# A change to a kernel

A Trainium2 kernel in raw Bass. Each change is traced through the code before it is run; then its result is given, and at the end why.

## The inputs

The reference program's inputs, by name, type and shape:

~~~text
x: float32 [8, 128, 128]
cond_1024: float32 [8, 128]
ctx_768: float32 [8, 128, 96]
L0_xcond_ln1_w: float32 [128]
L0_xcond_ln1_b: float32 [128]
L0_xcond_g1_w: float32 [128, 128]
L0_xcond_g1_b: float32 [128]
L0_xcond_b1_w: float32 [128, 128]
L0_xcond_b1_b: float32 [128]
L0_xcond_ln2_w: float32 [128]
L0_xcond_ln2_b: float32 [128]
L0_xcond_g2_w: float32 [128, 128]
L0_xcond_g2_b: float32 [128]
L0_xcond_b2_w: float32 [128, 128]
L0_xcond_b2_b: float32 [128]
L0_xcond_sa_wq: float32 [128, 1024]
L0_xcond_sa_wkv: float32 [128, 2048]
L0_xcond_sa_wo: float32 [1024, 128]
L0_xcond_sa_bo: float32 [128]
L0_xcond_ca_lnc_w: float32 [96]
L0_xcond_ca_lnc_b: float32 [96]
L0_xcond_ca_wq: float32 [128, 1024]
L0_xcond_ca_wkv: float32 [96, 2048]
L0_xcond_ca_wo: float32 [1024, 128]
L0_xcond_ca_bo: float32 [128]
L0_xcond_ff_w1: float32 [128, 512]
L0_xcond_ff_b1: float32 [512]
L0_xcond_ff_w2: float32 [512, 128]
L0_xcond_ff_b2: float32 [128]
L1_xcond_W_ada: float32 [128, 768]
L1_xcond_b_ada: float32 [768]
L1_xcond_W_qkv: float32 [128, 384]
L1_xcond_b_qkv: float32 [384]
L1_xcond_W_proj: float32 [128, 128]
L1_xcond_b_proj: float32 [128]
L1_xcond_W_ctx: float32 [96, 128]
L1_xcond_b_ctx: float32 [128]
L1_xcond_W_q: float32 [128, 128]
L1_xcond_W_k: float32 [128, 128]
L1_xcond_W_v: float32 [128, 128]
L1_xcond_W_out: float32 [128, 128]
L1_xcond_b_out: float32 [128]
L1_xcond_W_fc1: float32 [128, 512]
L1_xcond_b_fc1: float32 [512]
L1_xcond_W_fc2: float32 [512, 128]
L1_xcond_b_fc2: float32 [128]
~~~

## The kernel

This version passes the check below. Parts that the changes do not touch are left out, as marked.

~~~python
from contextlib import ExitStack
import numpy as np
import concourse.bass as bass
from concourse import mybir
F32 = mybir.dt.float32
BF16 = mybir.dt.bfloat16
ALU = mybir.AluOpType
ACT = mybir.ActivationFunctionType
AX = mybir.AxisListType
P = 128
B = 8
HALF = B // 2
BANK = HALF * P
DC = 96
H = 16
DH0 = 64
DH1 = 8
FF = 4
RUN = H // 2
RUNS = 4
ITEMS = RUNS * RUN
GROUPS = 4
SLOTS = H // GROUPS
GR = P // GROUPS
VW = 32
EPS0, EPS1 = 1e-5, 1e-6
VECS = ["g1_b", "b1_b", "g2_b", "b2_b", "ada1", "ada0", "ada3", "ada2", "ada5", "ada4", "ln1_w", "ln1_b", "ln2_w", "ln2_b",
        "lnc_w", "lnc_b", "b_q", "b_k", "b_v", "b_ctx"] + [f"ffb{c}" for c in range(FF)] + [f"fcb{c}" for c in range(FF)]
COL = {name: i for i, name in enumerate(VECS)}
ROWS = {name: i for i, name in enumerate(["sa_bo", "ca_bo", "ff_b2", "b_proj", "b_out", "b_fc2"])}
SQ = {name: i for i, name in enumerate(["q", "k", "v", "proj", "cq", "ck", "cv", "out", "ctx"])}
IDENT = 0
MASK = P
COND = MASK + SLOTS
VEC = COND + B
NFIRST = VEC + len(VECS)
COS = [NFIRST, NFIRST + P]
SIN = [NFIRST + 2 * P, NFIRST + 3 * P]
NSMALL = NFIRST + 4 * P
NMOD = 10
MOD_STAGES = [(0, 2), (2, NMOD)]
MODS = [0, 0, 2, 4, 6, 8]
SPLIT_XN = [[1, 2, 3, 4, 5], [1, 2, 3, 4]]
SPLIT_H = [[0, 1, 2, 3], [0, 1, 2, 3, 5]]
def place(s):
    return s // (2 * RUN), s // RUN % 2, s % RUN
def copied_by_act(s):
    return s < RUN or s % RUN in (0, 2, 4)
def swaps(m):
    return (m + 1) // 2
def build(nc, small_in, x_in, ctx_in, ctxT_in, wqkv_in, wswap_in, wmod_in, wsq_in, wff_in, row_in, out):
    es = ExitStack()
    with es:
        def sb(name, shape, dt=F32):
            return es.enter_context(nc.sbuf_tensor(name, shape, dt))
        def sem(name):
            return es.enter_context(nc.semaphore(name))
        def pair(name):
            return [sem(f"{name}{i}") for i in range(2)]
# ... lines 60 to 111 left out
        bank = [es.enter_context(nc.psum_tensor(f"bank{i}", [P, BANK], F32)) for i in range(8)]
        S, T, X, Y, O, W = bank[0:2], bank[2:4], bank[4], bank[5], bank[6], bank[7]
        SB = [S[0], S[1], X]
# ... lines 115 to 119 left out
        def vcol(name, n=P):
            return small[0:n, VEC + COL[name]:VEC + COL[name] + 1]
        def four(ap):
            return ap.rearrange("p (u t) -> p u t", u=HALF)
        def bcols(u):
            return slice(u * P, (u + 1) * P)
        def batches(half):
            return slice(HALF * half, HALF * (half + 1))
        def score_bank(s, hh):
            return SB[(2 * s + hh) % 3] if s < RUN else SB4[2 * (s % 2) + hh]
        def value_slots(half, hh):
            lanes = vst[:, half, :].rearrange("p (n w) -> p n w", w=2 * VW)
            return lanes[:, :, 48 * hh:48 * hh + DH1]
# ... lines 133 to 159 left out
        PROJ = [("ctx1", 0), ("ctx1", 1), ("ck", 0), ("ck", 1), ("cv", 0), ("cv", 1), ("q", 0), ("k", 0),
                ("q", 1), ("k", 1), ("cq", 0), ("cq", 1)]
        PROJ_BANK = [O, O, O, O, O, O, X, Y, Y, W, S[1], S[1]]
        AT = {what: i for i, what in enumerate(PROJ)}
        PROJ_SLOT = {9: 0, 10: 1, 17: 2, 18: 3, 25: 4, 26: 5}
        MLPS = {(0, 0): 0, (0, 1): 1, (1, 0): 2, (1, 1): 3}
# ... lines 166 to 168 left out
            def load_x(half):
                sp.dma_start(x[:, batches(half), :], x_in[batches(half), :, :].rearrange("b t d -> t b d")).then_inc(
                    ld_x[half], 16)
            def swap(m):
                for f in range(2):
                    sp.wait_ge(raw_out[f], m)
                    if m >= 2:
                        sp.wait_ge(roped[f], m - 1)
                    for e in range(2):
                        sp.dma_start(swp[e:P:2, m % 2, f, :], raw[1 - e:P:2, m % 2, f, :]).then_inc(swapped[f][m % 2], 16)
            def load(dst, src, done):
                sp.dma_start(dst, src).then_inc(done, 16)
# ... lines 181 to 212 left out
            def store(first, end):
                sp.dma_start(out[first:end, :, :].rearrange("b t d -> t b d"), x[:, first:end, :]).then_inc(stored, 16)
# ... lines 215 to 222 left out
            def inv_std(half, k):
                pool.wait_ge(ln_mv[half], k + 1)
                nc.gpsimd.tensor_tensor(rstd[:, half, :], vare[:, half, :], neg_half[:, 0:HALF], ALU.pow).then_inc(
                    ln_rstd[half], 1)
            def normalise_first(half, k):
                pool.wait_ge(ln_rstd[half], k + 1)
                for u in range(2):
                    last = nc.gpsimd.tensor_scalar(xn[:, HALF * half + u, :], x[:, HALF * half + u, :], mv[:, half, u, 0:1],
                                                   rstd[:, half, u:u + 1], ALU.subtract, ALU.mult)
                last.then_inc(ln_xn[half], 1)
            def context_inv_std(half):
                pool.wait_ge(ctx_mv, half + 1)
                nc.gpsimd.tensor_tensor(rstd_c[:, batches(half)], vare_c[:, batches(half)], neg_half[:, 0:HALF],
                                        ALU.pow).then_inc(ctx_rstd, 1)
            def clear_values(c0, c1):
                pool.memset(vst[:, :, :].rearrange("p a c -> p (a c)")[:, c0 * BANK:c1 * BANK], 0.0).then_inc(padded, 1)
            def ones_among_values():
                pool.wait_ge(padded, 3)
                lanes = vst[:, :, :].rearrange("p a (n w) -> p (a n) w", w=2 * VW)
                pool.memset(lanes[:, :, DH1:DH1 + 49:48], 1.0).then_inc(padded, 1)
            def rope_sine(m, f):
                pool.wait_ge(swapped[f][m % 2], 32 * swaps(m))
                nc.gpsimd.tensor_tensor(four(swp[:, m % 2, f, :]), four(swp[:, m % 2, f, :]), sin[f], ALU.mult).then_inc(
                    rope_sin[f], 1)
            def split_rows():
                pool.wait_ge(ld_rows, 16)
                src, done = rows, 0
                for j in range(3):
                    nc.gpsimd.tensor_copy(parts[:, j, :], src[:, :]).then_inc(row_part, 1)
                    done += 1
                    pool.wait_ge(row_part, done)
                    if j < 2:
                        nc.gpsimd.tensor_tensor(rest[:, :], src[:, :], parts[:, j, :], ALU.subtract).then_inc(row_part, 1)
                        done += 1
                        pool.wait_ge(row_part, done)
                        src = rest
            def mask_keys(a, half, j):
                pool.wait_ge(proj_out, AT["ck" if a else "k", half] + 1)
                if a:
                    for hh in range(2):
                        pool.wait_ge(scores1[hh], RUN * half + 2 * j + 2)
                ins = nc.gpsimd.tensor_scalar(km[:, half, j, :], k1[:, a, half, :], small[:, MASK + j:MASK + j + 1], None,
                                              ALU.mult)
                ins.then_inc(km_rest[half] if j else km_first[half], 1)
            def stage_values(half):
                pool.wait_ge(pv1, RUN * half + RUN)
                src = cv[:, half, :].rearrange("p (n h d) -> p n h d", h=2, d=DH1)
                for hh in range(2):
                    ins = nc.gpsimd.tensor_copy(value_slots(half, hh), src[:, :, hh, :])
                ins.then_inc(vst_out[half], 1)
            def l0_slot(s):
                if 0 <= s < ITEMS - 2:
                    pool.wait_ge(scores[0], s + 1)
                if 1 <= s + 1 < ITEMS - 1:
                    rope_sine(s + 1, 0)
                    rope_sine(s + 1, 1)
                background0(s)
# ... lines 280 to 325 left out
        def _(act):
            def load(dst, src, done):
                act.dma_start(dst, src).then_inc(done, 16)
            def load_wqkv(n):
                load(wqkv[:, n, :], wqkv_in[:, n, :], ld_wqkv[n])
            def load_table(i, func):
                nc.scalar.activation(primer[:, i:i + 1], small[:, 0:1], func)
            def scale_shift(k, half, src, first=0, end=HALF):
                act.wait_ge(ln_T[half], k + 1)
                if src is O:
                    act.wait_ge(ln_h_dve[half], SPLIT_H[half].index(k) + 1)
                act.wait_ge(mod_done, 1 if k < 2 else 2)
                j = MODS[k]
                for u in range(first, 2 if k in SPLIT_H[half] else end):
                    b = HALF * half + u
                    last = nc.scalar.activation(hT[:, half, bcols(u)], src[:, bcols(u)], ACT.Identity,
                                                bias=mod[:, j + 1, b:b + 1], scale=mod[:, j, b:b + 1])
                if end == HALF:
                    last.then_inc(ln_h[half], 1)
            def evacuate_raw(m, f):
                act.wait_ge(filled[f], m + 1)
                if m >= 3:
                    act.wait_ge(swapped[f][m % 2], 32 * swaps(m - 2))
                nc.scalar.activation(raw[:, m % 2, f, :], (X, Y)[f][:, :], ACT.Copy).then_inc(raw_out[f], 1)
            def evacuate_v(m):
                act.wait_ge(filled_v, m + 1)
                nc.scalar.activation(v0[:, m % 4, :], T[1][:, :], ACT.Copy).then_inc(v_out, 1)
            def exp0(s, hh):
                act.wait_ge(rowmax[hh], s + 1)
                for u in range(HALF):
                    last = nc.scalar.activation(prob[:, hh, bcols(u)], S[hh][:, bcols(u)], ACT.Exp,
                                                bias=nmax[:, s % 2, hh, u:u + 1], accum_out=zsum[:, s % 2, hh, u:u + 1])
                last.then_inc(exps[hh], 1)
            def copy_T0(s):
                act.wait_ge(probs_T[1], s + 1)
                nc.scalar.activation(probT[:, s % 2, 1, :], T[1][:, :], ACT.Copy).then_inc(copied[1], 1)
            def evacuate_o(s):
                act.wait_ge(pv, s + 1)
                nc.scalar.activation(oT[:, s % 2, :], O[:, :], ACT.Copy).then_inc(o_out, 1)
# ... lines 365 to 381 left out
            def evacuate_values(half):
                act.wait_ge(proj_v, half + 1)
                act.wait_ge(padded, 4)
                src = (T[1], Y)[half][:, :].rearrange("p (n h d) -> p n h d", h=2, d=DH1)
                for hh in range(2):
                    ins = nc.scalar.activation(value_slots(half, hh), src[:, :, hh, :], ACT.Copy)
                ins.then_inc(vst_out[half], 1)
            def context_scale_shift(half):
                act.wait_ge(ctx_T, half + 1)
                nc.scalar.activation(ctxnT[:, half, :], O[0:DC, :], ACT.Identity, bias=vcol("lnc_b", DC),
                                     scale=vcol("lnc_w", DC)).then_inc(ctx_h, 1)
            def gelu(layer, half, c, src):
                j = FF * MLPS[layer, half] + c
                act.wait_ge(up_done, j + 1)
                nc.scalar.activation(gT[:, c, :], src[:, :], ACT.Gelu_apprx_tanh if layer else ACT.Gelu,
                                     bias=vcol(f"{'fcb' if layer else 'ffb'}{c}")).then_inc(gelu_done, 1)
# ... lines 398 to 424 left out
            def background0(s):
                if s == 4:
                    scale_shift(0, 1, O)
                if s in (6, 8):
                    context_scale_shift(s // 2 - 3)
                if s in PROJ_SLOT:
                    evacuate_proj(*PROJ[PROJ_SLOT[s]])
                if s in (13, 21):
                    scale_shift(1, s // RUN - 1, O)
                if s == 30:
                    scale_shift(3, 0, X)
            def exp1(s, hh):
                act.wait_ge(rowmax1[hh], s + 1)
                for u in range(HALF):
                    last = nc.scalar.activation(prob1[:, s % 2, hh, bcols(u)], score_bank(s, hh)[:, bcols(u)], ACT.Exp,
                                                bias=nmax[:, s % 2, hh, u:u + 1])
                last.then_inc(exps1[hh], 1)
            def copy_T1(s):
                act.wait_ge(probs_T1[1], s + 1)
                nc.scalar.activation(probT1[:, s % 2, 1, :], T[1][:, :], ACT.Copy).then_inc(copied1[1], 1)
            def evacuate_o1(g):
                act.wait_ge(pv1, 4 * g + 4)
                nc.scalar.activation(oS[:, :], O[:, :], ACT.Copy).then_inc(os_out, 1)
            def evacuate_last_o1(first, end):
                act.wait_ge(pv1, ITEMS - 4 + end)
                act.wait_ge(back, 7)
                nc.scalar.activation(oS[:, first * P:end * P], O[:, first * P:end * P], ACT.Copy).then_inc(os_out, 1)
            def evacuate_attention(run):
                act.wait_ge(att_T, run + 1)
                if run < 2:
                    ins = nc.scalar.activation(oT[:, run % 2, :], Y[:, :], ACT.Identity, bias=vcol("b_v"))
                else:
                    ins = nc.scalar.activation(oT[:, run % 2, :], Y[:, :], ACT.Copy)
                ins.then_inc(att_out, 1)
            def l1_slot(s):
# ... lines 460 to 476 left out
                if s == 5:
                    exp1(s, 1)
                if 1 <= s <= ITEMS and copied_by_act(s):
                    copy_T1(s - 1)
                if s % 4 == 1 and 5 <= s <= ITEMS + 1:
                    evacuate_o1(s // 4 - 1)
                if s == 6:
                    scale_shift(3, 1, Y)
                if s < ITEMS and s != 5:
                    exp1(s, 1)
                background1(s)
            def background1(s):
                for run in range(3):
                    if s == RUN * run + 11:
                        evacuate_attention(run)
                if s == 3:
                    scale_shift(2, 1, Y)
                if s == 4:
                    load_table(2, ACT.Gelu)
                    for c in range(FF):
                        gelu(0, 1, c, (Y, W, S[1], T[1])[c])
                    load_table(3, ACT.Exp)
            def last_items():
                scale_shift(5, 0, Y, 0, 2)
                exp1(ITEMS - 1, 0)
                exp1(ITEMS - 1, 1)
                scale_shift(5, 0, Y, 2, HALF)
                evacuate_last_o1(0, 3)
                load_table(4, ACT.Gelu_apprx_tanh)
                evacuate_last_o1(3, 4)
                gelu(1, 0, 0, S[1])
                gelu(1, 0, 1, W)
                evacuate_attention(3)
                gelu(1, 0, 2, X)
                gelu(1, 0, 3, S[0])
                scale_shift(5, 1, Y)
                for c in range(FF):
                    gelu(1, 1, c, (S[0], S[1], X, T[0])[c])
# ... lines 515 to 531 left out
        def _(dve):
            links = [0]
            def link(ins):
                links[0] += 1
                ins.then_inc(dve_link, 1)
                dve.wait_ge(dve_link, links[0])
            def residual(r, half, src, done, count):
                xs = x[:, batches(half), :]
                dve.wait_ge(done, count)
                nc.vector.tensor_tensor(xs, xs, four(src[:, :]), ALU.add).then_inc(x_sum[half], 1)
                dve.wait_ge(x_sum[half], r + 1)
            def ln_stats(k, half):
                for u in range(HALF):
                    last = nc.vector.bn_stats(st[:, half, u, :], x[:, HALF * half + u, :])
                link(last)
            def ln_aggregate(k, half):
                for u in range(HALF):
                    last = nc.vector.bn_aggr(mv[:, half, u, :], st[:, half, u, :])
                link(last)
                nc.vector.tensor_scalar(vare[:, half, :], mv[:, half, :, 1], EPS0 if k < 3 else EPS1, None,
                                        ALU.add).then_inc(ln_mv[half], 1)
            def ln_normalise(k, half, first=0, end=HALF):
                split = k in SPLIT_XN[half]
                dve.wait_ge(ln_rstd[half], k + 1)
                for u in range(2 if split else first, end):
                    last = nc.vector.tensor_scalar(xn[:, HALF * half + u, :], x[:, HALF * half + u, :], mv[:, half, u, 0:1],
                                                   rstd[:, half, u:u + 1], ALU.subtract, ALU.mult)
                if end == HALF:
                    last.then_inc(ln_xn_dve[half] if split else ln_xn[half], 1)
            def scale_shift_last(k, half, src):
                dve.wait_ge(ln_T[half], k + 1)
                j = MODS[k]
                for u in range(2, HALF):
                    b = HALF * half + u
                    last = nc.vector.tensor_scalar(hT[:, half, bcols(u)], src[:, bcols(u)], mod[:, j, b:b + 1],
                                                   mod[:, j + 1, b:b + 1], ALU.mult, ALU.add)
                last.then_inc(ln_h_dve[half], 1)
            def context_stats(half):
                if half == 0:
                    dve.wait_ge(ld_ctx, 16)
                for b in range(HALF * half, HALF * (half + 1)):
                    last = nc.vector.bn_stats(st_c[:, b, :], ctx[:, b, :])
                link(last)
            def context_aggregate(half):
                for b in range(HALF * half, HALF * (half + 1)):
                    last = nc.vector.bn_aggr(mv_c[:, b, :], st_c[:, b, :])
                link(last)
                nc.vector.tensor_scalar(vare_c[:, batches(half)], mv_c[:, batches(half), 1], EPS0, None, ALU.add).then_inc(
                    ctx_mv, 1)
            def context_normalise(half, first):
                dve.wait_ge(ctx_rstd, half + 1)
                for b in range(HALF * half + first, HALF * half + first + 2):
                    last = nc.vector.tensor_scalar(ctx[:, b, :], ctx[:, b, :], mv_c[:, b, 0:1], rstd_c[:, b:b + 1],
                                                   ALU.subtract, ALU.mult)
                if first:
                    last.then_inc(ctx_n, 1)
            def silu_condition():
                dve.wait_ge(exp_c, 1)
                link(nc.vector.tensor_scalar(silu[:, 1, :], silu[:, 0, :], 1.0, None, ALU.add))
                link(nc.vector.reciprocal(silu[:, 2, :], silu[:, 1, :]))
                nc.vector.tensor_tensor(silu[:, 3, :], silu[:, 2, :], condT, ALU.mult).then_inc(silu_done, 1)
            def modulation(stage, src):
                (j0, j1), ln = MOD_STAGES[stage], ("ln1", "ln2")[stage]
                dve.wait_ge(mod_ps, stage + 1)
                bias = small[:, VEC + j0:VEC + j1].unsqueeze(2).broadcast_to([P, j1 - j0, B])
                products = src[:, 0:(j1 - j0) * B].rearrange("p (j b) -> p j b", b=B)
                nc.vector.tensor_tensor(mod[:, j0:j1, :], products, bias, ALU.add).then_inc(mod_read, 1)
                dve.wait_ge(mod_read, stage + 1)
                link(nc.vector.tensor_scalar(mod[:, j0:j1:2, :], mod[:, j0:j1:2, :], 1.0, None, ALU.add))
                link(nc.vector.scalar_tensor_tensor(mod[:, j0 + 1, :], mod[:, j0, :], vcol(f"{ln}_b"), mod[:, j0 + 1, :],
                                                    ALU.mult, ALU.add))
                nc.vector.tensor_scalar(mod[:, j0, :], mod[:, j0, :], vcol(f"{ln}_w"), None, ALU.mult).then_inc(mod_done, 1)
            def row_max(s, hh):
                dve.wait_ge(scores[hh], s + 1)
                nc.vector.tensor_reduce(nmax[:, s % 2, hh, :], four(S[hh][:, :]), AX.X, ALU.max, negate=True).then_inc(
                    rowmax[hh], 1)
            def normalise(s, hh):
                dve.wait_ge(exps[hh], s + 1)
                nc.vector.reciprocal(rz[:, s % 2, hh, :], zsum[:, s % 2, hh, :]).then_inc(recips[hh], 1)
                dve.wait_ge(recips[hh], s + 1)
                nc.vector.tensor_tensor(four(prob[:, hh, :]), four(prob[:, hh, :]),
                                        rz[:, s % 2, hh, :].unsqueeze(2).broadcast_to([P, HALF, P]), ALU.mult).then_inc(
                    norms[hh], 1)
            def copy_T0(s):
                dve.wait_ge(probs_T[0], s + 1)
                nc.vector.tensor_copy(probT[:, s % 2, 0, :], T[0][:, :]).then_inc(copied[0], 1)
            def rope_cosine(m, f):
                if m:
                    dve.wait_ge(raw_out[f], m)
                else:
                    dve.wait_ge(filled[f], 1)
                nc.vector.tensor_tensor(four(qk[:, m % 2, f, :]), four((X, Y)[f][:, :]), cos[f], ALU.mult).then_inc(
                    rope_cos[f], 1)
            def rope_sum(m, f):
                if m:
                    dve.wait_ge(rope_sin[f], m)
                else:
                    dve.wait_ge(first_sin[f], 1)
                dve.wait_ge(rope_cos[f], m + 1)
                nc.vector.tensor_tensor(qk[:, m % 2, f, :], qk[:, m % 2, f, :], swp[:, m % 2, f, :], ALU.add).then_inc(
                    roped[f], 1)
            def first_rope(f):
                dve.wait_ge(first_swap[f], 1)
                nc.vector.tensor_tensor(four(swp[:, 0, f, :]), four(S[f][:, :]), sin[f], ALU.mult).then_inc(first_sin[f], 1)
                rope_cosine(0, f)
                rope_sum(0, f)
            def l0_slot(s):
                if s >= 1 and s != 30:
                    normalise(s - 1, 1)
                row_max(s, 0)
# ... lines 642 to 659 left out
            def middle0(s):
                if s == 27:
                    ln_aggregate(2, 0)
            def shift0(s):
                if s == 4:
                    scale_shift_last(0, 1, O)
                if s in (13, 21):
                    scale_shift_last(1, s // RUN - 1, O)
                if s == 28:
                    scale_shift_last(2, 0, O)
# ... lines 670 to 704 left out
            def mask_first_keys(half):
                dve.wait_ge(proj_out, AT["k", half] + 1)
                nc.vector.tensor_scalar(km[:, half, 0, :], k1[:, 0, half, :], small[:, MASK:MASK + 1], None,
                                        ALU.mult).then_inc(km_first[half], 1)
            def row_max1(s, hh):
                dve.wait_ge(scores1[hh], s + 1)
                nc.vector.tensor_reduce(nmax[:, s % 2, hh, :], four(score_bank(s, hh)[:, :]), AX.X, ALU.max,
                                        negate=True).then_inc(rowmax1[hh], 1)
            def copy_T1(s, hh):
                dve.wait_ge(probs_T1[hh], s + 1)
                nc.vector.tensor_copy(probT1[:, s % 2, hh, :], T[hh][:, :]).then_inc(copied1[hh], 1)
# ... lines 716 to 764 left out
            def background1(s):
                for run in range(3):
                    e = RUN * run
                    if run and s == e + 8:
                        divide(2 * run)
                    if s == e + 10:
# ... lines 771 to 778 left out
            def last_items():
                row_max1(ITEMS - 1, 0)
                row_max1(ITEMS - 1, 1)
                for s in (ITEMS - 2, ITEMS - 1):
                    copy_T1(s, 0)
                    copy_T1(s, 1)
                divide(6)
                dve.wait_ge(o_norm, 7)
                divide(7)
                residual(4, 1, W, acc_done[1], 3)
                ln_stats(5, 1)
                ln_aggregate(5, 1)
                ln_normalise(5, 1)
                scale_shift_last(5, 1, W)
                residual(5, 0, T[1], acc_done[0], 4)
                for i in range(2):
                    dve.wait_ge(acc_done[1], 4 + i)
                    xs = x[:, HALF + 2 * i:HALF + 2 * i + 2, :]
                    nc.vector.tensor_tensor(xs, xs, four((W, Y)[i][:, :])[:, 2 * i:2 * i + 2, :], ALU.add).then_inc(x_sum[1], 1)
# ... lines 798 to 822 left out
        def _(pe):
            def mm(o, lhsT, rhs, start, stop):
                return nc.tensor.matmul(o, lhsT, rhs, start=start, stop=stop, skip_group_check=True)
            def keep_warm(count, dst):
                for _ in range(count):
                    mm(dst[:, :], idle[:, 0:P], idle[:, :], True, True)
            def transpose_norm(k, half, dst):
                pe.wait_ge(ln_xn[half], k + 1)
                if k in SPLIT_XN[half]:
                    pe.wait_ge(ln_xn_dve[half], SPLIT_XN[half].index(k) + 1)
                for u in range(HALF):
                    last = nc.tensor.transpose(dst[u // 2][:, bcols(u)], xn[:, HALF * half + u, :], ident)
                last.then_inc(ln_T[half], 1)
            def wait_hT(k, half):
                pe.wait_ge(ln_h[half], k + 1)
                if k in SPLIT_H[half]:
                    pe.wait_ge(ln_h_dve[half], SPLIT_H[half].index(k) + 1)
            def seed(name, dst, first=0, end=HALF):
                pe.wait_ge(row_moved, 48)
                cols = slice(ROWS[name] * P, (ROWS[name] + 1) * P)
                mm(four(dst[:, :])[:, first:end, :], ones[:, :],
                   parts_row[:, cols].unsqueeze(1).broadcast_to([3, end - first, P]), True, False)
            def modulation(stage, dst):
                j0, j1 = MOD_STAGES[stage]
                pe.wait_ge(ld_mod[stage], 16 * (stage + 1))
                for j in range(j0, j1):
                    last = mm(dst[:, (j - j0) * B:(j - j0 + 1) * B], wmod[:, bcols(j)],
                              condT if j < 4 else silu[:, 3, :], True, True)
                last.then_inc(mod_ps, 1)
            def fill(m, f):
                a, half, n = place(m)
                if n == 0:
                    wait_hT(a, half)
                    if a:
                        pe.wait_ge(ctx_h, half + 1)
                if half == 0 and f == 0:
                    pe.wait_ge(ld_wqkv[a * RUN + n], 16)
                kv, width = (ctxnT, DC) if a else (hT, P)
# ... lines 861 to 930 left out
            def project_out(s):
                a, half, n = place(s)
                if n == 0:
                    if s:
                        run = s // RUN - 1
                        pe.wait_ge(x_sum[run % 2], run // 2 + 1)
                    seed("ca_bo" if a else "sa_bo", W)
                pe.wait_ge(o_out, s + 1)
                for u in range(HALF):
                    last = mm(W[:, bcols(u)], oT[:, s % 2, bcols(u)], wqkv[:, a * RUN + n, 3 * P:], False, False)
                last.then_inc(wo_done, 1)
            def project_values(half):
                dst = (T[1], Y)[half]
                if half:
                    pe.wait_ge(o_norm, 1)
                else:
                    pe.wait_ge(copied[1], 31)
                for u in range(HALF):
                    last = mm(dst[:, bcols(u)], hT[:, half, bcols(u)], wsq[:, SQ["v"] * P:(SQ["v"] + 1) * P], True, True)
                last.then_inc(proj_v, 1)
            def project(what, half):
                i = AT[what, half]
                dst = PROJ_BANK[i]
                if i == 0:
                    pe.wait_ge(ld_sq, 32)
                    pe.wait_ge(ld_ctxT, 16)
                if what in ("ck", "cv"):
                    pe.wait_ge(proj_out, AT["ctx1", half] + 1)
                if what == "q":
                    wait_hT(3, half)
                if what == "cq":
                    wait_hT(4, half)
                weights = wsq[0:DC if what == "ctx1" else P, SQ["ctx" if what == "ctx1" else what] * P:][:, 0:P]
                src = {"ctx1": ctxT, "ck": ctx1T, "cv": ctx1T}.get(what, hT)
                if what == "cv":
                    for u in range(HALF):
                        last = mm(dst[:, bcols(u)], src[:, half, bcols(u)], weights, True, True)
                else:
                    last = mm(dst[:, :], weights, src[:, half, :], True, True)
                last.then_inc(proj, 1)
            def up(layer, half, c, dst):
                off = 2 * FF * P * layer
                if c == 0:
                    wait_hT(5 if layer else 2, half)
                    pe.wait_ge(ld_ff, 64)
                mm(dst[:, :], wff[:, off + c * P:off + (c + 1) * P], hT[:, half, :], True, True).then_inc(up_done, 1)
            def down(layer, half, dst, first=0, end=FF):
                off = 2 * FF * P * layer
                if first == 0:
                    seed("b_fc2" if layer else "ff_b2", dst)
                for c in range(first, end):
                    pe.wait_ge(gelu_done, FF * MLPS[layer, half] + c + 1)
                    for u in range(HALF):
                        last = mm(dst[:, bcols(u)], gT[:, c, bcols(u)], wff[:, off + (FF + c) * P:off + (FF + c + 1) * P],
                                  False, False)
                if end == FF:
                    last.then_inc(acc_done[half], 1)
            def fill_swapped(f):
                mm(S[f][:, :], wswap[:, f * P:(f + 1) * P], hT[:, 0, :], True, True).then_inc(first_swap[f], 1)
            def first_fills():
                wait_hT(0, 0)
                pe.wait_ge(ld_wqkv[0], 16)
                pe.wait_ge(ld_swap, 16)
                fill_swapped(1)
                fill(0, 1)
                fill_swapped(0)
                fill(0, 0)
                fill(0, 2)
                fill(1, 0)
                fill(1, 1)
            def l0_slot(s):
                score(s)
                if s == 0:
                    fill(1, 2)
                if s >= 1:
                    transpose_probs(s - 1, 1)
                if s + 2 < ITEMS:
                    fill(s + 2, 0)
                if s >= 2:
                    project_out(s - 2)
                if s == 30:
                    prob_values(29)
                if s != 29:
                    background0(s)
                if s == 0:
                    fill(2, 1)
                    fill(2, 2)
                elif s + 2 < ITEMS:
                    fill(s + 2, 2)
                    fill(s + 2, 1)
                if s == 29:
                    background0(s)
                if s == 31:
                    project("q", 0)
                    project("k", 0)
                    project_values(0)
                if s == 31:
                    prob_values(s - 1)
                transpose_probs(s, 0)
                if 1 <= s < 30:
                    prob_values(s - 1)
                if s == 28:
                    pe.wait_ge(exps[0], 29)
                    up(0, 0, 0, S[0])
                    pe.wait_ge(exps[1], 29)
                    up(0, 0, 1, S[1])
                    pe.wait_ge(rope_cos[0], 31)
                    up(0, 0, 2, X)
                    pe.wait_ge(v_out, 31)
                    up(0, 0, 3, T[1])
            def background0(s):
                if s >= 2:
                    pe.wait_ge(o_out, s - 1)
                if s == 4:
                    transpose_norm(0, 1, [O, O])
                if s in (6, 8):
                    half = s // 2 - 3
                    pe.wait_ge(ctx_n, half + 1)
                    for u in range(HALF):
                        last = nc.tensor.transpose(O[0:DC, bcols(u)], ctx[:, HALF * half + u, :], ident)
                    last.then_inc(ctx_T, 1)
                if s in PROJ_SLOT:
                    project(*PROJ[PROJ_SLOT[s]])
                if s in (13, 21):
                    transpose_norm(1, s // RUN - 1, [O, O])
                if s == 15:
                    pe.wait_ge(silu_done, 1)
                    modulation(1, O)
                if s == 28:
                    transpose_norm(2, 0, [O, O])
                if s == 29:
                    down(0, 0, O)
                if s == 30:
                    pe.wait_ge(rope_cos[0], ITEMS)
                    pe.wait_ge(rope_cos[1], ITEMS)
                    transpose_norm(3, 0, [X, Y])
            def score1(s):
                a, half, n = place(s)
                j = n // 2
                if n == 0:
                    pe.wait_ge(proj_out, AT["cq" if a else "q", half] + 1)
                    pe.wait_ge(km_first[half], a + 1)
                elif n % 2 == 0:
                    pe.wait_ge(km_rest[half], (SLOTS - 1) * a + j)
                if s >= 1:
                    pe.wait_ge(exps1[0], s if s < RUN else s - 1)
                if s >= 2:
                    pe.wait_ge(exps1[1], s - 1)
                if s == 5:
                    pe.wait_ge(gelu_done, FF + 3)
                if s == RUN:
                    pe.wait_ge(proj_out, AT["k", 1] + 1)
                for u in range(HALF):
                    for hh in range(2):
                        g = (2 * n + hh) % GROUPS
                        lanes = slice(GR * g, GR * (g + 1))
                        ins = mm(score_bank(s, hh)[:, bcols(u)], q1[lanes, half, bcols(u)], km[lanes, half, j, bcols(u)],
                                 True, True)
                        if u == HALF - 1:
                            ins.then_inc(scores1[hh], 1)
            def transpose_probs1(s, hh):
                pe.wait_ge(exps1[hh], s + 1)
                if s:
                    pe.wait_ge(copied1[hh], s)
                if s == 4 and hh:
                    pe.wait_ge(gelu_done, 2 * FF)
                for u in range(HALF):
                    last = nc.tensor.transpose(T[hh][:, bcols(u)], prob1[:, s % 2, hh, bcols(u)], ident)
                last.then_inc(probs_T1[hh], 1)
            def prob_values1(s):
                a, half, n = place(s)
                for hh in range(2):
                    pe.wait_ge(copied1[hh], s + 1)
                if n == 0:
                    pe.wait_ge(vst_out[half], a + 1)
                if s == 0:
                    pe.wait_ge(o_out, ITEMS)
                if s % 4 == 0 and s:
                    pe.wait_ge(os_out, s // 4)
                if s == ITEMS - 1:
                    pe.wait_ge(os_out, 8)
                for u in range(HALF):
                    for hh in range(2):
                        c = (u * H + 2 * n + hh) * VW
                        last = mm(O[VW * u:VW * (u + 1), bcols(s % 4)], vst[:, half, c:c + VW], probT1[:, s % 2, hh, bcols(u)],
                                  hh == 0, hh == 1)
                last.then_inc(pv1, 1)
            def turn_back(g):
                pe.wait_ge(os_out, g + 1)
                if g == 0:
                    pe.wait_ge(proj_out, AT["q", 1] + 1)
                elif g == 1:
                    pe.wait_ge(vst_out[1], 1)
                elif g == 6:
                    pe.wait_ge(exps1[1], ITEMS - 1)
                elif g == 7:
                    wait_hT(5, 0)
                elif g % 2:
                    pe.wait_ge(o_norm, g)
                else:
                    pe.wait_ge(ln_h[(g // 2 - 1) % 2], 5 + (g // 2 - 1) // 2)
                for i in range(4):
                    if (g, i) == (7, 3):
                        pe.wait_ge(os_out, 9)
                    last = nc.tensor.transpose((W if g == 6 else Y)[:, bcols(i)], oS[:, bcols(i)], ident)
                last.then_inc(back, 1)
            def attention_T(run):
                pe.wait_ge(o_norm, 2 * run + 2)
                for u in range(HALF):
                    last = nc.tensor.transpose(Y[:, bcols(u)], oN[:, HALF * (run % 2) + u, :], ident)
                last.then_inc(att_T, 1)
            def project_attention(run):
                pe.wait_ge(att_out, run + 1)
                if run == 3:
                    pe.wait_ge(gelu_done, 2 * FF + 2)
                dst = Y if run < 3 else W
                seed("b_out" if run // 2 else "b_proj", dst)
                weights = wsq[:, SQ["out" if run // 2 else "proj"] * P:][:, 0:P]
                for u in range(HALF):
                    last = mm(dst[:, bcols(u)], oT[:, run % 2, bcols(u)], weights, False, False)
                last.then_inc(acc_done[run % 2], 1)
            def l1_slot(s):
                if s < ITEMS:
                    score1(s)
                if s == 0:
                    transpose_probs(ITEMS - 1, 1)
                    project_out(ITEMS - 2)
                    prob_values(ITEMS - 1)
                if s == 5:
                    down(0, 1, Y, first=1)
                for run in range(3):
                    if s == RUN * run + 12:
                        project_attention(run)
                    if s == RUN * run + 14:
                        transpose_norm(4 + run // 2, run % 2, [Y, Y])
                if s == RUN - 1:
                    project("q", 1)
                    project("k", 1)
                if s == RUN:
                    turn_back(0)
                if s in (2 * RUN - 1, 3 * RUN - 1):
                    pe.wait_ge(exps1[0], s)
                    project("cq", s // RUN - 1)
                if 2 <= s <= ITEMS + 1:
                    prob_values1(s - 2)
                if 1 <= s <= ITEMS:
                    transpose_probs1(s - 1, 0)
                    transpose_probs1(s - 1, 1)
                if s == RUN:
                    project_values(1)
                background1(s)
            def background1(s):
                for run in range(3):
                    e = RUN * run
                    if run and s == e + 8:
                        turn_back(2 * run)
                    if s == e + 10:
                        turn_back(2 * run + 1)
                    if s == e + 11:
                        attention_T(run)
                if s == 1:
                    project_out(ITEMS - 1)
                if s == 3:
                    transpose_norm(2, 1, [Y, W])
                if s == 4:
                    up(0, 1, 0, Y)
                    up(0, 1, 1, W)
                    pe.wait_ge(exps1[1], 4)
                    up(0, 1, 2, S[1])
                    pe.wait_ge(copied1[1], 4)
                    up(0, 1, 3, T[1])
                    pe.wait_ge(gelu_done, FF + 1)
                    down(0, 1, Y, end=1)
                if s == 6:
                    transpose_norm(3, 1, [Y, W])
            def last_items():
                score1(31)
                prob_values1(29)
                transpose_probs1(30, 0)
                transpose_probs1(30, 1)
                turn_back(6)
                transpose_probs1(31, 0)
                prob_values1(30)
                transpose_probs1(31, 1)
                pe.wait_ge(exps1[0], ITEMS - 1)
                up(1, 0, 0, S[1])
                prob_values1(31)
                turn_back(7)
                pe.wait_ge(o_norm, 7)
                up(1, 0, 1, W)
                attention_T(3)
                up(1, 0, 2, X)
                project_attention(3)
                up(1, 0, 3, S[0])
                down(1, 0, T[1], end=3)
                transpose_norm(5, 1, [Y, W])
                down(1, 0, T[1], first=3)
                pe.wait_ge(gelu_done, 3 * FF)
                for c in range(FF):
                    up(1, 1, c, (S[0], S[1], X, T[0])[c])
                for i in range(2):
                    seed("b_fc2", (W, Y)[i], 2 * i, 2 * i + 2)
                    for c in range(FF):
                        pe.wait_ge(gelu_done, 3 * FF + c + 1)
                        for u in (2 * i, 2 * i + 1):
                            off = (3 * FF + c) * P
                            last = mm((W, Y)[i][:, bcols(u)], gT[:, c, bcols(u)], wff[:, off:off + P], False, False)
                    last.then_inc(acc_done[1], 1)
            pe.wait_ge(presets, 2)
            keep_warm(11, Y)
            pe.wait_ge(ld_small, 16)
            modulation(0, Y)
            keep_warm(8, X)
            transpose_norm(0, 0, [T[0], T[1]])
            pe.wait_ge(mod_read, 1)
            first_fills()
            for s in range(ITEMS):
                l0_slot(s)
            for s in range(ITEMS - 1):
                l1_slot(s)
            last_items()
def _packed(i):
    def pad(a):
        return np.concatenate([a, np.zeros((P - a.shape[0], *a.shape[1:]), a.dtype)], axis=0)
    wqkv = []
    for a in ("sa", "ca"):
        q, kv, o = i[f"L0_xcond_{a}_wq"], pad(i[f"L0_xcond_{a}_wkv"]), i[f"L0_xcond_{a}_wo"]
        for s in range(RUN):
            c = slice(P * s, P * (s + 1))
            wqkv.append(np.concatenate([q[:, c], kv[:, c], kv[:, H * DH0:][:, c], o[c, :]], axis=1))
    pairs = np.arange(P) ^ 1
    wswap = np.concatenate([wqkv[0][:, 0:P][:, pairs], wqkv[0][:, P:2 * P][:, pairs]], axis=1)
    order = np.concatenate([np.arange(DH1) + DH1 * (g + GROUPS * s) for g in range(GROUPS) for s in range(SLOTS)])
    wq1, wk1, wv1 = (i["L1_xcond_W_qkv"][:, P * j:P * (j + 1)] for j in range(3))
    ada = [i["L1_xcond_W_ada"][:, P * j:P * (j + 1)] for j in (1, 0, 3, 2, 5, 4)]
    wmod = np.concatenate([i["L0_xcond_g1_w"], i["L0_xcond_b1_w"], i["L0_xcond_g2_w"], i["L0_xcond_b2_w"], *ada], axis=1)
    wsq = np.concatenate([wq1[:, order], wk1[:, order], wv1, i["L1_xcond_W_proj"], i["L1_xcond_W_q"][:, order],
                          i["L1_xcond_W_k"][:, order], i["L1_xcond_W_v"], i["L1_xcond_W_out"], pad(i["L1_xcond_W_ctx"])],
                         axis=1)
    def down(a):
        return a.reshape(FF, P, P).transpose(1, 0, 2).reshape(P, FF * P)
    wff = np.concatenate([i["L0_xcond_ff_w1"], down(i["L0_xcond_ff_w2"]), i["L1_xcond_W_fc1"], down(i["L1_xcond_W_fc2"])],
                         axis=1)
    bqkv = i["L1_xcond_b_qkv"].reshape(3, P)
    b_ada = i["L1_xcond_b_ada"].reshape(6, P)
    vecs = [i["L0_xcond_" + n] for n in ("g1_b", "b1_b", "g2_b", "b2_b")] + [b_ada[j] for j in (1, 0, 3, 2, 5, 4)]
    vecs += [i["L0_xcond_" + n] for n in ("ln1_w", "ln1_b", "ln2_w", "ln2_b")]
    vecs += [pad(i["L0_xcond_ca_lnc_w"]), pad(i["L0_xcond_ca_lnc_b"]), bqkv[0][order], bqkv[1][order], bqkv[2],
             i["L1_xcond_b_ctx"]]
    vecs += list(i["L0_xcond_ff_b1"].reshape(FF, P)) + list(i["L1_xcond_b_fc1"].reshape(FF, P))
    rows = np.concatenate([i["L0_xcond_sa_bo"], i["L0_xcond_ca_bo"], i["L0_xcond_ff_b2"], i["L1_xcond_b_proj"],
                           i["L1_xcond_b_out"], i["L1_xcond_b_fc2"]]).reshape(-1, P)
    chan = np.arange(P) % DH0
    inv = (np.float32(1.0) / np.float32(10000.0) ** (np.arange(0, DH0, 2, dtype=np.float32) / np.float32(DH0)))
    ang = (np.arange(P, dtype=np.float32)[:, None] * inv.astype(np.float32)[None, :]).astype(np.float32)
    cos, sin = np.cos(ang).T[chan // 2], np.sin(ang).T[chan // 2]
    sin = np.where(chan[:, None] % 2 == 0, -sin, sin)
    scale = np.float32(DH0 ** -0.5)
    mask = (np.arange(P)[:, None] % GR // DH1 == np.arange(SLOTS)[None, :])
    first = np.concatenate([np.eye(P), mask], axis=1).astype(np.float32)
    tables = np.concatenate([scale * cos, cos, scale * sin, sin], axis=1).astype(np.float32)
    small = np.concatenate([first, i["cond_1024"].T, np.stack(vecs, axis=1), tables], axis=1)
    return {
        "small": small, "x": i["x"], "ctx": i["ctx_768"], "ctxT": i["ctx_768"].reshape(B * P, DC).T,
        "wqkv": np.stack(wqkv, axis=1), "wswap": wswap, "wmod": wmod, "wsq": wsq, "wff": wff, "row": rows,
    }
def kernel(**inputs):
    import concourse.bacc as bacc
    from concourse.bass_utils import run_bass_kernel_spmd
    nc = bacc.Bacc("TRN2", target_bir_lowering=False, num_devices=1)
    arrays, args = {}, []
    for name, a in _packed({k: np.asarray(v) for k, v in inputs.items()}).items():
        arrays[f"in_{name}"] = np.ascontiguousarray(a)
        args.append(nc.dram_tensor(f"in_{name}", a.shape, F32, kind="ExternalInput").ap())
    args.append(nc.dram_tensor("out_x", (B, P, P), F32, kind="ExternalOutput").ap())
    build(nc, *args)
    return run_bass_kernel_spmd(nc, [arrays], core_ids=[0]).results[0]["out_x"]
~~~

## The check

Each version is built for the chip and then run in the instruction-level simulator with its race detector on. The run must end, and the outputs must be finite and agree with the reference within bounds. A version can fail by a data race, a semaphore race, a deadlock, NaN or inf, wrong values, a read of memory that it has not written, or a refusal by the build. The simulator fills memory that was never written with NaN and refuses most reads of bytes that still belong to an earlier tile.

## Change 1, to the kernel above

~~~diff
--- before.py
+++ after.py
@@ -1171,7 +1171,8 @@
                 if s in (2 * RUN - 1, 3 * RUN - 1):
                     pe.wait_ge(exps1[0], s)
                     project("cq", s // RUN - 1)
-                if 2 <= s <= ITEMS + 1:
+                if s % 2 and s >= 3:
+                    prob_values1(s - 3)
                     prob_values1(s - 2)
                 if 1 <= s <= ITEMS:
                     transpose_probs1(s - 1, 0)
@@ -1205,6 +1206,7 @@
                     transpose_norm(3, 1, [Y, W])
             def last_items():
                 score1(31)
+                prob_values1(28)
                 prob_values1(29)
                 transpose_probs1(30, 0)
                 transpose_probs1(30, 1)
~~~

### Trace

1. The diff, hunk by hunk.
 - Hunk 1, PE `l1_slot`: `prob_values1(s - 2)` under `2 <= s <= ITEMS + 1` becomes `prob_values1(s - 3)` then `prob_values1(s - 2)` under `s % 2 and s >= 3`. Touched: bank O, `vst`, `probT1`, `pv1`; waits on `copied1`, `vst_out`, `o_out`, `os_out`.
 - Hunk 2, PE `last_items`: adds `prob_values1(28)` before `prob_values1(29)`. Same resources.

2. Is each item issued once and in order? `for s in range(ITEMS - 1)` runs s = 0..30. Slot 3 issues 0,1; slot 5 issues 2,3; slot 17 issues 14,15; slot 29 issues 26,27; slot 30 issues none. `last_items` then issues 28, 29, 30, 31. All 32 appear in order, and `pv1` still equals item + 1 after each.

3. Could `probT1[:, s % 2]` be overwritten before a delayed even item reads it? The copies wait only on `probs_T1[hh] >= s + 1`, so protection is PE order.
 - Slot 2 transposes item 1, copied to slot 1; item 0 stays in slot 0.
 - Slot 3 issues PV(0), PV(1), then transposes item 2, whose copy goes to slot 0 after PV(0).
 - Slot 4 transposes item 3 into slot 1; PV(1) was issued in slot 3.
 - Slot 17: PV(14), PV(15), then transpose 16. Slot 30 transposes 29; PV(27) preceded it.
 - In `last_items`, PV(28) precedes `transpose_probs1(30, 0)`.
 The Trainium skill's TensorE page states that MATMULs start and complete in program order, and a PE transpose is a MATMUL. Each reader therefore finishes before the transpose whose semaphore releases the overwriting copy.

4. Which waits left the even slots? At slot 4, PV(2) waited for `copied1[hh] >= 3`. The next call, `transpose_probs1(3, hh)`, carries `pe.wait_ge(copied1[hh], s)`, also 3, so T is still guarded. The `os_out`, `vst_out` and `o_out` waits moved with their items. At slot 10, `turn_back(1)` waits by itself for `os_out` 2 and `vst_out[1]` 1; slot 1's `project_out(ITEMS - 1)` already waits for `o_out` 32.

5. Can the delay starve a `pv1` consumer? `evacuate_o1(g)` runs in ACT slot 4g+5 and needs 4g+4, meaning PV(4g+3). For g=0 that is PV(3) in PE slot 5; for g=6, PV(27) in slot 29. Both are where they stood. `stage_values` needs 8 and 16: PV(7) in slot 9 and PV(15) in slot 17, also unmoved. Every printed threshold before the tail ends on an odd item, which did not move.

6. Can oS or O be reused early? PV(4) waits `os_out >= 1`, and evacuation g=0 needs only PV(3), so no cycle. For oS, evacuation 1 needs PV(7) in slot 9, after `turn_back(0)` in slot 8; evacuation 3 needs PV(15) in slot 17, after `turn_back(2)` in slot 16. PV(28) waits `os_out >= 7`, met by g=6 after PV(27). PV(31) waits for 8, supplied by `evacuate_last_o1(0, 3)` after PV(30) and `back` 7; `turn_back(6)` precedes PV(30). The tail runs through.

7. Does `vst` change under a late reader? `stage_values(0)` waits for `pv1` 8, after all items of run 0; PV(16) in slot 19 waits `vst_out[0] >= 2`. PV(24) in slot 27 waits for 2 on half 1. Closed on both sides.

8. Do two back-to-back items spoil accumulation in O? PV(0) writes columns `bcols(0)`, PV(1) `bcols(1)`; each quadrant's group is hh=0 with start, then hh=1, before the next begins on that quadrant. The PSUM page says `first_mm` clears bits, not data, so finished columns survive.

9. Mixed increments: `copied1[1]` is raised by ACT and DVE, but transpose s waits for count s, so increments stay sequential. The hidden ACT and DVE slot bodies, `divide` and SB4 are not visible; the printed order of transposes and scores they depend on is unchanged.

10. Weighing: no fault was found. The riskiest access is the delayed read of `probT1` slot 0 by PV(s-3), closed by its issue ahead of `transpose_probs1(s - 1, 0)` together with the `probs_T1` wait in the copies. The forecast is a pass, with remaining doubt in the omitted lines.

Verdict before the run: it passes the check (chance of passing: 93 in 100).

### Result

The version passed the check. It also gave the right result on a Trainium2 chip.

## Why change 1 passed

A near version deadlocked:

~~~text
DeadlockException: Deadlock detected!
simulate(): machine quiescent with 50 timeline(s) still parked — deadlock:
  core 0 I-1826: parked on SemWait { wait: SyncWait { sync_type: semaphore, id: 217, ant_name: Some("pv1"), wait_mode: sem_ge_imm, wait_value: Some(31), wait_reg: None }, receive_overhead_ns: 4 }
  core 0 I-3168: parked on SemWait { wait: SyncWait { sync_type: semaphore, id: 219, ant_name: Some("back"), wait_mode: sem_ge_imm, wait_value: Some(8), wait_reg: None }, receive_overhead_ns: 7 }
[cut]
~~~

From that version to this one:

~~~diff
--- before.py
+++ after.py
@@ -1207,4 +1207,5 @@
             def last_items():
                 score1(31)
+                prob_values1(28)
                 prob_values1(29)
                 transpose_probs1(30, 0)
~~~

The riskiest place is the tail. Slot s = 30 is even and issues no `prob_values1`, so after slot 29 the count `pv1` stands at 28 (items 0 to 27). Item 28 must then be issued by `last_items`, and `prob_values1(28)` does that: with items 29 and 30, `pv1` reaches 31.

ACT's `evacuate_last_o1(0, 3)` waits for `ITEMS - 4 + end`, which is 31, and raises `os_out` from 7 to 8. PE's `prob_values1(31)` waits for `os_out` 8.

Without the added line, `pv1` stops at 30 after item 30. The 31st increment could only come from item 31, which waits for the evacuation, which waits for 31: a cycle. The printed part of the message shows one end of it: a wait on `pv1` for 31 is parked, the count that this evacuation asks for. A wait on `back` for 8 is also parked. The eighth `back` comes from `turn_back(7)`, which PE issues after `prob_values1(31)`, so its waiter (likely in `divide`, whose lines are left out) starves too.

Earlier slots hold because PE keeps PV(s - 3) ahead of the transposes of item s - 1. The TensorE page says MATMULs complete in program order. The deadlock rule itself comes from the code's counts and the message.

The trace in hindsight. The forecast was right. Step 2, counting all 32 items, and step 6, tracing `pv1`, `os_out` and `back` through the tail, decided it; recounted, 7 evacuations precede the tail and item 31 needs the eighth. Step 3's two `probT1` slots, step 5's thresholds (items 3, 7, 15, 27) and step 7's `vst_out` counts also recount correctly. Step 9 left `divide`, SB4 and the hidden ACT and DVE slot bodies open; the simulator pass settles those doubts for the checker, and the chip run gave the right result there.

To carry over. When a loop is changed to issue two items on every other trip, list the items by number through the last trip and the code after the loop, then check that the producer's count reaches each wait there before the producer itself waits on that consumer.
